# A change to a kernel

A Trainium2 kernel in Tile for eight cores. Each change is traced through the code before it is run; then its result is given, and at the end why.

## The inputs

From the reference program:

~~~python
kernel_name = 'mk_sandwich_d1_jaxref_r4_cc52a4'
_drawn_inputs = setup_float32
def setup_float32(seed: int=0):
    np.random.seed(seed)
    _w = jnp.asarray
    def _L0_attn_setup():
        import jax, jax.numpy as jnp
        import numpy as np
        import math
        D_MODEL = 256
        NUM_HEADS = 16
        key = jax.random.key(0)
        k1, k2, k3 = jax.random.split(key, 3)
        B, S = (2, 512)
        x = jax.random.normal(k1, (B, S, D_MODEL), dtype=jnp.float32)
        W_kqv = jax.random.normal(k2, (D_MODEL, 3 * D_MODEL), dtype=jnp.float32) * (1.0 / math.sqrt(D_MODEL))
        m = jax.random.normal(k3, (NUM_HEADS, 1, 1), dtype=jnp.float32)
        return {'x': x, 'W_kqv': W_kqv, 'm': m}
    _L0_attn_in = _L0_attn_setup()
    def _L0_ffn_setup():
        import jax, jax.numpy as jnp
        import numpy as np
        D_IN, D_HID = (256, 1024)
        def _ternary(key, shape):
            return jax.random.randint(key, shape, -1, 2).astype(jnp.float32)
        def _tlin(x, w, s):
            return jnp.einsum('bsi,oi->bso', x, w) * s
        key = jax.random.key(0)
        ks = jax.random.split(key, 12)
        inv = lambda fan: 1.0 / np.sqrt(fan).astype(np.float32)
        return {'x': jax.random.normal(ks[0], (4, 512, D_IN), dtype=jnp.float32), 'w1_w': _ternary(ks[1], (D_HID, D_IN)), 'w1_s': jax.random.uniform(ks[2], (D_HID,), dtype=jnp.float32) * inv(D_IN), 'w2_w': _ternary(ks[3], (D_HID, D_IN)), 'w2_s': jax.random.uniform(ks[4], (D_HID,), dtype=jnp.float32) * inv(D_IN), 'h1_w': _ternary(ks[5], (D_HID, D_HID)), 'h1_s': jax.random.uniform(ks[6], (D_HID,), dtype=jnp.float32) * inv(D_HID), 'h2_w': _ternary(ks[7], (D_HID, D_HID)), 'h2_s': jax.random.uniform(ks[8], (D_HID,), dtype=jnp.float32) * inv(D_HID), 'w3_w': _ternary(ks[9], (D_IN, D_HID)), 'w3_s': jax.random.uniform(ks[10], (D_IN,), dtype=jnp.float32) * inv(D_HID)}
    _L0_ffn_in = _L0_ffn_setup()
    _d = {'L0_attn_x': _L0_attn_in['x'], 'L0_attn_W_kqv': _L0_attn_in['W_kqv'], 'L0_attn_m': _L0_attn_in['m'], 'L0_ffn_w1_w': _L0_ffn_in['w1_w'], 'L0_ffn_w1_s': _L0_ffn_in['w1_s'], 'L0_ffn_w2_w': _L0_ffn_in['w2_w'], 'L0_ffn_w2_s': _L0_ffn_in['w2_s'], 'L0_ffn_h1_w': _L0_ffn_in['h1_w'], 'L0_ffn_h1_s': _L0_ffn_in['h1_s'], 'L0_ffn_h2_w': _L0_ffn_in['h2_w'], 'L0_ffn_h2_s': _L0_ffn_in['h2_s'], 'L0_ffn_w3_w': _L0_ffn_in['w3_w'], 'L0_ffn_w3_s': _L0_ffn_in['w3_s']}
    _x0 = _d['L0_attn_x']
    _d['L0_attn_x'] = jax.random.normal(jax.random.fold_in(jax.random.key(0), 1), (2, 2048, 256), dtype=_x0.dtype)
    del _x0
    return _d
def setup_float32(seed=0):
    import zlib
    import numpy as np
    out = dict(_drawn_inputs(seed))
    spreads = {}
    factors = {}
    for name, (base, spread) in spreads.items():
        noise = np.random.default_rng([zlib.crc32(name.encode()), seed]).standard_normal(out[name].shape)
        drawn = base * np.exp(spread * noise) if base else spread * noise
        out[name] = jnp.asarray(drawn.astype(out[name].dtype))
    for name, factor in factors.items():
        out[name] = (out[name] * factor).astype(out[name].dtype)
    return out
def setup_inputs():
    return {k: jnp.asarray(v).astype(jnp.bfloat16) for k, v in setup_float32(0).items()}
~~~

## The kernel

This version passes the check below.

~~~python
import contextlib
import numpy as np
import ml_dtypes
import concourse.bass as bass
from concourse import mybir
BF = mybir.dt.bfloat16
F32 = mybir.dt.float32
I32 = mybir.dt.int32
ALU = mybir.AluOpType
ACT = mybir.ActivationFunctionType
EPS = 1e-5
S = 2048
D = 256
H = 16
HID = 1024
NT = 4
def input_shard_spec():
    return {"L0_attn_x": ("core_a", None, None)}
def _tables():
    bf = ml_dtypes.bfloat16
    aug_k = np.zeros((128, 512), np.float32)
    n = np.arange(512)
    for a in range(4):
        aug_k[32 * a + 16] = n % 128
        aug_k[32 * a + 17] = n - n % 128
        aug_k[32 * a + 20] = 1.0
    aug_q = np.zeros((4, 128, 512), np.float32)
    strip = np.zeros((4, 128, 32), np.float32)
    for i in range(4):
        q = 4 * n + i
        for a in range(4):
            aug_q[i, 32 * a + 18] = q % 128
            aug_q[i, 32 * a + 19] = q - q % 128
        k_l = np.arange(128)[:, None]
        r = np.arange(32)[None, :]
        strip[i] = np.where(k_l <= 4 * r + i, 0.0, -1.0e30)
    sel = np.zeros((128, 3), np.float32)
    for a in range(4):
        sel[32 * a + 16 : 32 * a + 18, 0] = 1.0
        sel[32 * a + 18 : 32 * a + 20, 1] = 1.0
        sel[32 * a + 17, 2] = 1.0
    ident = np.eye(128, dtype=np.float32)
    return aug_k.astype(bf), aug_q.astype(bf), strip.astype(bf), sel, ident.astype(bf)
def kernel(tc, ins, outs):
    nc = tc.nc
    aug_k_np, aug_q_np, strip_np, sel_np, ident_np = _tables()
    aug_k_d = nc.inline_tensor(aug_k_np, name="aug_k_d")
    aug_q_d = nc.inline_tensor(aug_q_np, name="aug_q_d")
    strip_d = nc.inline_tensor(strip_np, name="strip_d")
    sel_d = nc.inline_tensor(sel_np, name="sel_d")
    ident_d = nc.inline_tensor(ident_np, name="ident_d")
    x = ins["L0_attn_x"]
    w_kqv = ins["L0_attn_W_kqv"]
    m_in = ins["L0_attn_m"]
    out = outs[0]
    groups = [list(range(8))]
    pid_a = nc.scalar.partition_id() % 4
    pid_p = nc.gpsimd.partition_id() % 4
    PE = mybir.EngineType.PE
    AC = mybir.EngineType.Activation
    with contextlib.ExitStack() as st:
        const = st.enter_context(tc.sbuf_pool(name="const", bufs=1))
        stat = st.enter_context(tc.sbuf_pool(name="stat", bufs=6))
        work = st.enter_context(tc.sbuf_pool(name="work", bufs=2))
        ppool = st.enter_context(tc.sbuf_pool(name="ppool", bufs=2))
        ps_s = st.enter_context(tc.psum_pool(name="ps_s", bufs=1))
        ps_o = st.enter_context(tc.psum_pool(name="ps_o", bufs=1))
        ps_m = st.enter_context(tc.psum_pool(name="ps_m", bufs=2))
        xk = [const.tile([128, 4, D], BF, name=f"xk{n}") for n in range(4)]
        xq = const.tile([128, NT, D], BF, name="xq")
        wsb = const.tile([128, 2, 3 * D], BF, name="wsb")
        ident = const.tile([128, 128], BF, name="ident")
        aug_k = const.tile([128, 512], BF, name="aug_k")
        aug_q = const.tile([128, 512], BF, name="aug_q")
        strip = const.tile([128, 32], BF, name="strip")
        sel = const.tile([128, 3], F32, name="sel")
        mt = const.tile([128, 4], BF, name="mt")
        def load_xk(n):
            nc.sync.dma_start(
                out=xk[n][:], in_=x[0, 512 * n : 512 * (n + 1), :].rearrange("(j p) d -> p j d", p=128)
            )
        load_xk(0)
        xq_src = x[0].rearrange("(t r i) d -> i r t d", t=NT, r=128, i=4)
        nc.scalar.dma_start(out=xq[:], in_=xq_src[bass.ds(pid_a, 1)].rearrange("o r t d -> (o r) t d"))
        nc.sync.dma_start(out=wsb[:], in_=w_kqv[:, :].rearrange("(c p) n -> p c n", p=128))
        nc.sync.dma_start(out=ident[:], in_=ident_d[:, :])
        nc.gpsimd.dma_start(out=sel[:], in_=sel_d[:, :])
        nc.vector.memset(mt[:], 0.0)
        m_v = m_in[:, :, :].rearrange("(g a) b c -> a (b c) g", a=4)
        for a in range(4):
            nc.gpsimd.dma_start(out=mt[32 * a + 16 : 32 * a + 20, :], in_=m_v[a].broadcast_to([4, 4]))
        nc.gpsimd.dma_start(out=aug_q[:], in_=aug_q_d[bass.ds(pid_p, 1)].rearrange("o p n -> (o p) n"))
        nc.gpsimd.dma_start(out=strip[:], in_=strip_d[bass.ds(pid_p, 1)].rearrange("o p n -> (o p) n"))
        nc.sync.dma_start(out=aug_k[:], in_=aug_k_d[:, :])
        load_xk(1)
        def load_t(name, rows, cols):
            w = ins[name]
            t_ = const.tile([128, cols // 128, rows], BF, name=name + "_T")
            nc.sync.dma_start_transpose(out=t_[:], in_=w[:, :])
            return t_
        def load_s(name, rows):
            sb = const.tile([128, rows], BF, name=name + "_b")
            nc.gpsimd.dma_start(out=sb[:], in_=ins[name][:].unsqueeze(0).broadcast_to([128, rows]))
            return sb
        h1t = load_t("L0_ffn_h1_w", HID, HID)
        load_xk(2)
        load_xk(3)
        w1t = load_t("L0_ffn_w1_w", HID, D)
        w2t = load_t("L0_ffn_w2_w", HID, D)
        h2t = load_t("L0_ffn_h2_w", HID, HID)
        w3t = load_t("L0_ffn_w3_w", D, HID)
        s_h1 = load_s("L0_ffn_h1_s", HID)
        s_w1 = load_s("L0_ffn_w1_s", HID)
        s_w2 = load_s("L0_ffn_w2_s", HID)
        s_h2 = load_s("L0_ffn_h2_s", HID)
        s_w3 = load_s("L0_ffn_w3_s", D)
        def fold_scale(eng, wt, sb, chunks):
            for c in range(chunks):
                eng.tensor_tensor(out=wt[:, c, :], in0=wt[:, c, :], in1=sb[:], op=ALU.mult)
        neg_half = const.tile([128, 4], F32, name="neg_half")
        nc.gpsimd.memset(neg_half[:], -0.5)
        kcol = const.tile([128, 4, 4], F32, name="kcol")
        qcol = const.tile([128, 4], F32, name="qcol")
        cneg = const.tile([128, 4], F32, name="cneg")
        wkp = const.tile([128, 2, H, 32], BF, name="wkp")
        wqp = const.tile([128, 2, H, 32], BF, name="wqp")
        va = const.tile([128, 16, H, 17], BF, name="va")
        nc.vector.memset(wkp[:], 0.0)
        nc.vector.memset(wqp[:], 0.0)
        nc.gpsimd.memset(va[:, :, :, 16:17], 1.0)
        pdiag = {}
        for n in (3, 2):
            for b in range(2):
                t_ = const.tile([128, n, 4, 128], BF, name=f"pdiag{n}_{b}")
                nc.gpsimd.memset(t_[:], 0.0)
                pdiag[n, b] = t_
        for c in range(2):
            nc.vector.tensor_copy(
                out=wkp[:, c, :, 0:16], in_=wsb[:, c, 0:256].rearrange("p (h e) -> p h e", e=16)
            )
            nc.vector.tensor_scalar(
                out=wqp[:, c, :, 0:16], in0=wsb[:, c, 256:512].rearrange("p (h e) -> p h e", e=16),
                scalar1=1.0 / 16.0, scalar2=None, op0=ALU.mult,
            )
        nc.vector.tensor_scalar(out=qcol[:], in0=mt[:], scalar1=sel[:, 0:1], scalar2=None, op0=ALU.mult)
        nc.vector.tensor_scalar(out=cneg[:], in0=mt[:], scalar1=0.0, scalar2=-1.0, op0=ALU.max, op1=ALU.mult)
        nc.vector.tensor_scalar(out=cneg[:], in0=cneg[:], scalar1=sel[:, 1:2], scalar2=None, op0=ALU.mult)
        for n in range(4):
            nc.vector.scalar_tensor_tensor(
                out=kcol[:, n, :], in0=sel[:, 2:3].broadcast_to([128, 4]), scalar=512.0 * n, in1=cneg[:],
                op0=ALU.mult, op1=ALU.add,
            )
        def rstd_of(mv, n):
            r = stat.tile([128, 4], F32, name="rstd")
            nc.vector.tensor_scalar(out=r[:, 0:n], in0=mv, scalar1=EPS, scalar2=None, op0=ALU.add)
            nc.gpsimd.tensor_tensor(out=r[:, 0:n], in0=r[:, 0:n], in1=neg_half[:, 0:n], op=ALU.pow)
            return r
        def normalize(src, name, eng):
            mv = stat.tile([128, 4, 2], F32, name="mv")
            for j in range(4):
                bs = stat.tile([128, 6], F32, name="bs")
                nc.vector.bn_stats(out=bs[:], in_=src[:, j, :])
                nc.vector.bn_aggr(out=mv[:, j, :], in_=bs[:])
            r = rstd_of(mv[:, :, 1], 4)
            xh = const.tile([128, 4, D], BF, name=name)
            for j in range(4):
                eng.tensor_scalar(
                    out=xh[:, j, :], in0=src[:, j, :], scalar1=mv[:, j, 0:1], scalar2=r[:, j : j + 1],
                    op0=ALU.subtract, op1=ALU.mult,
                )
            return xh
        def transposed(xh, name, copy):
            pst = ps_m.tile([128, 2, 512], BF, name="ps")
            for j in range(4):
                for c in range(2):
                    nc.tensor.transpose(
                        pst[:, c, 128 * j : 128 * (j + 1)], xh[:, j, 128 * c : 128 * (c + 1)], ident[:]
                    )
            xt = const.tile([128, 2, 512], BF, name=name)
            copy(out=xt[:], in_=pst[:])
            return xt
        ka, qa = {}, {}
        def project_strips(w, xt, g, out, col, aug):
            ps = ps_m.tile([128, 512], F32, name="ps")
            for c in range(2):
                nc.tensor.matmul(
                    ps[:], lhsT=w[:, c, 4 * g : 4 * g + 4, :], rhs=xt[:, c, :], start=(c == 0), stop=(c == 1)
                )
            nc.vector.scalar_tensor_tensor(
                out=out, in0=ps[:], scalar=col, in1=aug[:], op0=ALU.add, op1=ALU.add
            )
        def chunk_pieces(n, xh):
            hold = {}
            def tr():
                hold["xt"] = transposed(xh, f"xt{n}", nc.vector.tensor_copy)
                ka[n] = const.tile([128, 4, 512], BF, name=f"ka{n}")
            def k_piece(g):
                project_strips(wkp, hold["xt"], g, ka[n][:, g, :], kcol[:, n, g : g + 1], aug_k)
            def v_piece(jj):
                ps = ps_m.tile([128, 2, D], F32, name="ps")
                for u in range(2):
                    j = 2 * jj + u
                    for c in range(2):
                        nc.tensor.matmul(
                            ps[:, u, :], lhsT=hold["xt"][:, c, 128 * j : 128 * (j + 1)], rhs=wsb[:, c, 512:768],
                            start=(c == 0), stop=(c == 1),
                        )
                return lambda: nc.scalar.copy(
                    out=va[:, 4 * n + 2 * jj : 4 * n + 2 * jj + 2, :, 0:16],
                    in_=ps[:].rearrange("p u (h e) -> p u h e", e=16),
                )
            out = [(0.6, tr)]
            out += [(0.55, lambda g=g: k_piece(g)) for g in range(4)]
            out += [(0.55, lambda jj=jj: v_piece(jj)) for jj in range(2)]
            return out
        banks = []
        for t in range(NT):
            for s in range(t + 1):
                for h in range(H):
                    banks.append((t, s, h))
        units = []
        p_ = 0
        while p_ < len(banks):
            n = 3 if len(units) % 2 == 0 else 2
            units.append(banks[p_ : p_ + n])
            p_ += n
        NU = len(units)
        sps, pts, otile, attn = {}, {}, {}, {}
        def emit_qk(u):
            n = 3 if u % 2 == 0 else 2
            ps = ps_s.tile([128, n, 512], F32, name=f"s{n}")
            sps[u] = ps
            for kk in range(4):
                for b, (t, s, h) in enumerate(units[u]):
                    g, a = h // 4, h % 4
                    lo = 32 * kk if s == t else 0
                    nc.tensor.matmul(
                        ps[:, b, 128 * kk + lo : 128 * kk + 128],
                        lhsT=ka[s][32 * a : 32 * a + 21, g, 128 * kk : 128 * kk + 128],
                        rhs=qa[g][32 * a : 32 * a + 21, 128 * t + lo : 128 * t + 128],
                        start=True, stop=True,
                    )
        def strided(base, dims):
            return bass.AP(tensor=base.tensor, offset=base.offset, ap=[base.ap[0]] + dims)
        def emit_exp(u):
            n = 3 if u % 2 == 0 else 2
            ps = sps.pop(u)
            diag = [b for b, (t, s, h) in enumerate(units[u]) if s == t]
            full = [b for b, (t, s, h) in enumerate(units[u]) if s != t]
            src = {}
            if diag:
                d0, d1 = diag[0], diag[-1] + 1
                nd = d1 - d0
                base = ps[:, d0, 0:32]
                strips = strided(base, [[512, nd], [160, 4], [1, 32]])
                mk = strip[:].unsqueeze(1).unsqueeze(1).broadcast_to([128, nd, 4, 32])
                nc.vector.tensor_tensor(out=strips, in0=strips, in1=mk, op=ALU.add)
                pd = pdiag[n, (u // 2) % 2]
                for b in diag:
                    src[b] = pd
            if full:
                f0, f1 = full[0], full[-1] + 1
                pt = ppool.tile([128, n, 4, 128], BF, name=f"pt{n}")
                for b in full:
                    src[b] = pt
                nc.scalar.activation(
                    out=pt[:, f0:f1].rearrange("p a k q -> p a (k q)"), in_=ps[:, f0:f1, :], func=ACT.Exp
                )
            if diag:
                for kk in range(4):
                    lo = 32 * kk
                    nc.scalar.activation(
                        out=pd[:, d0:d1, kk, lo:128], in_=ps[:, d0:d1, 128 * kk + lo : 128 * kk + 128], func=ACT.Exp
                    )
            pts[u] = src
        def emit_pv(u):
            src = pts.pop(u)
            for b, (t, s, h) in enumerate(units[u]):
                first = s == 0 and h == 0
                if first:
                    otile[t] = ps_o.tile([128, H, 17], F32, name="o")
                for kk in range(4):
                    nc.tensor.matmul(
                        otile[t][:, h, :], lhsT=src[b][:, b, kk, :], rhs=va[:, 4 * s + kk, h, :],
                        start=(first and kk == 0), stop=(s == t and kk == 3), skip_group_check=True,
                    )
                if s == t and h == H - 1:
                    o = otile[t]
                    rec = stat.tile([128, H], F32, name="rec")
                    nc.vector.reciprocal(rec[:], o[:, :, 16])
                    at = const.tile([128, H, 16], F32, name=f"at{t}")
                    nc.vector.tensor_tensor(
                        out=at[:], in0=o[:, :, 0:16], in1=rec[:].unsqueeze(2).broadcast_to([128, H, 16]), op=ALU.mult
                    )
                    attn[t] = at
        def small_ln(src, dst, dt_):
            mv = stat.tile([128, 2], F32, name="mv1")
            bs = stat.tile([128, 6], F32, name="bs1")
            nc.vector.bn_stats(out=bs[:], in_=src)
            nc.vector.bn_aggr(out=mv[:], in_=bs[:])
            r = rstd_of(mv[:, 1:2], 1)
            y = work.tile([128, D], dt_, name=dst)
            nc.vector.tensor_scalar(
                out=y[:], in0=src, scalar1=mv[:, 0:1], scalar2=r[:, 0:1], op0=ALU.subtract, op1=ALU.mult
            )
            return y
        def ffn_pieces(t, cc, sem, mine, every):
            hold = {}
            def pre():
                atf = attn[t][:].rearrange("p h e -> p (h e)")
                lnx = small_ln(atf, "lnx", F32)
                x1 = work.tile([128, D], F32, name="x1")
                nc.vector.tensor_tensor(out=x1[:], in0=lnx[:], in1=xq[:, t, :], op=ALU.add)
                hold["x1"] = x1
                hold["xh"] = small_ln(x1[:], "xh1", BF)
            def tr():
                pst = ps_m.tile([128, 2, 128], BF, name="ps")
                for c in range(2):
                    nc.tensor.transpose(pst[:, c, :], hold["xh"][:, 128 * c : 128 * (c + 1)], ident[:])
                xt1 = work.tile([128, 2, 128], BF, name="xt1")
                nc.vector.tensor_copy(out=xt1[:], in_=pst[:])
                hold["xt"] = xt1
                hold["h0"] = work.tile([128, 8, 128], BF, name="h0")
            def l0_a(half):
                pa = ps_m.tile([128, 4, 128], F32, name="ps")
                hold["pa"] = pa
                for u in range(4):
                    mm = 4 * half + u
                    for c in range(2):
                        nc.tensor.matmul(
                            pa[:, u, :], lhsT=w1t[:, c, 128 * mm : 128 * (mm + 1)], rhs=hold["xt"][:, c, :],
                            start=(c == 0), stop=(c == 1),
                        )
            def l0_b(half):
                pa = hold["pa"]
                pb = ps_m.tile([128, 4, 128], F32, name="ps")
                for u in range(4):
                    mm = 4 * half + u
                    for c in range(2):
                        nc.tensor.matmul(
                            pb[:, u, :], lhsT=w2t[:, c, 128 * mm : 128 * (mm + 1)], rhs=hold["xt"][:, c, :],
                            start=(c == 0), stop=(c == 1),
                        )
                def act():
                    th = work.tile([128, 4, 128], F32, name="th")
                    nc.scalar.activation(out=th[:], in_=pa[:], func=ACT.Tanh, scale=0.5)
                    zz = work.tile([128, 4, 128], F32, name="zz")
                    nc.vector.scalar_tensor_tensor(
                        out=zz[:], in0=th[:], scalar=1.0, in1=pa[:], op0=ALU.add, op1=ALU.mult
                    )
                    nc.vector.scalar_tensor_tensor(
                        out=hold["h0"][:, 4 * half : 4 * half + 4, :], in0=zz[:], scalar=0.5, in1=pb[:],
                        op0=ALU.mult, op1=ALU.mult,
                    )
                return act
            def hidden(li, half, part):
                wt = (h1t, h2t)[li]
                src = hold[f"h{li}"]
                if part == 0:
                    hold["pp", half] = ps_m.tile([128, 4, 128], F32, name="ps")
                pp = hold["pp", half]
                for u in (2 * part, 2 * part + 1):
                    mm = 4 * half + u
                    for c in range(8):
                        nc.tensor.matmul(
                            pp[:, u, :], lhsT=wt[:, c, 128 * mm : 128 * (mm + 1)], rhs=src[:, c, :],
                            start=(c == 0), stop=(c == 7),
                        )
                if half == 1 and part == 1:
                    def act():
                        dst = work.tile([128, 8, 128], BF, name=f"h{li + 1}")
                        hold[f"h{li + 1}"] = dst
                        for hf in range(2):
                            nc.scalar.activation(
                                out=dst[:, 4 * hf : 4 * hf + 4, :], in_=hold["pp", hf][:], func=ACT.Gelu
                            )
                    return act
            def last():
                po = ps_m.tile([128, D], F32, name="ps")
                for c in range(8):
                    nc.tensor.matmul(
                        po[:], lhsT=hold["h2"][:, c, :], rhs=w3t[:, c, :], start=(c == 0), stop=(c == 7)
                    )
                l2 = small_ln(po[:], "l2", F32)
                nc.vector.tensor_tensor(out=mine[:], in0=l2[:], in1=hold["x1"][:], op=ALU.add)
                cc.remote_dma_broadcast_einops(every[:], mine[:], remote_sem=sem, repeat="R p f -> S p R f")
                cc.wait_inc(sem, 16, acquire=[every[:]])
                dst = out[:, :, :].rearrange("b (t r i) d -> t r b (i d)", t=NT, r=128, i=4)[t]
                nc.sync.dma_start(out=dst, in_=every[:].rearrange("r (b i) d -> r b (i d)", b=2))
            out_ = [(0.0, pre), (0.9, None), (0.15, tr), (0.4, None)]
            for half in range(2):
                out_ += [(0.55, lambda half=half: l0_a(half)), (0.55, lambda half=half: l0_b(half))]
            out_ += [(0.7, None)]
            for li in range(2):
                for half in range(2):
                    for part in range(2):
                        out_.append((1.05, lambda li=li, half=half, part=part: hidden(li, half, part)))
                out_ += [(0.7, None)]
            out_.append((1.05, last))
            return out_
        mines = [const.tile([128, D], BF, name=f"mine{t}") for t in range(NT)]
        everys = [const.tile([128, 8, D], BF, name=f"every{t}") for t in range(NT)]
        xhq = normalize(xq, "xhq", nc.vector)
        xh = {0: normalize(xk[0], "xh0", nc.vector)}
        filler = []
        pending = []
        def run_pending():
            while pending:
                pending.pop(0)()
        def fill(budget):
            while filler and budget > 0:
                cost, fn = filler.pop(0)
                budget -= cost
                if fn is not None:
                    later = fn()
                    if later is not None:
                        pending.append(later)
            return budget
        def unit_of(t):
            idx = max(i for i, b in enumerate(banks) if b[0] == t)
            return next(k for k, un in enumerate(units) if banks[idx] in un)
        with tc.manual_schedule(engines={PE, AC}):
            xqt = transposed(xhq, "xqt", nc.scalar.copy)
            for g in range(4):
                qa[g] = const.tile([128, 512], BF, name=f"qa{g}")
                project_strips(wqp, xqt, g, qa[g][:], qcol[:, g : g + 1], aug_q)
            for cost, fn in chunk_pieces(0, xh[0]):
                later = fn()
                if later is not None:
                    later()
            xh[1] = normalize(xk[1], "xh1k", nc.gpsimd)
            xh[2] = normalize(xk[2], "xh2k", nc.gpsimd)
            xh[3] = normalize(xk[3], "xh3k", nc.gpsimd)
            fold_scale(nc.vector, w1t, s_w1, 2)
            fold_scale(nc.vector, w2t, s_w2, 2)
            fold_scale(nc.gpsimd, h1t, s_h1, 8)
            fold_scale(nc.gpsimd, h2t, s_h2, 8)
            fold_scale(nc.vector, w3t, s_w3, 8)
            filler += chunk_pieces(1, xh[1])
            filler += chunk_pieces(2, xh[2])
            filler += chunk_pieces(3, xh[3])
            coll = None
            emit_qk(0)
            emit_qk(1)
            emit_exp(0)
            bal = 0.0
            for u in range(1, NU + 1):
                if u < NU:
                    emit_exp(u)
                run_pending()
                if u + 1 < NU:
                    emit_qk(u + 1)
                emit_pv(u - 1)
                for t in range(NT - 1):
                    if u - 1 == unit_of(t):
                        if coll is None and t == 0:
                            pass
                        if t >= 0:
                            if coll is None:
                                coll = tc.collective(
                                    replica_groups=groups, shared_outs=[e[:] for e in everys], sems=NT
                                )
                                cc = st.enter_context(coll)
                            filler += ffn_pieces(t, cc, cc.sems[t], mines[t], everys[t])
                bal = min(fill(bal + 0.73), 0.73)
            run_pending()
            fill(1e9) if False else None
            while filler or pending:
                fill(0.01)
                run_pending()
            filler += ffn_pieces(NT - 1, cc, cc.sems[NT - 1], mines[NT - 1], everys[NT - 1])
            while filler or pending:
                fill(0.01)
                run_pending()
~~~

## The check

Each version is built for the chip and then run in the instruction-level simulator with its race detector on. The run must end, and the outputs must be finite and agree with the reference within bounds. A version can fail by a data race, a semaphore race, a deadlock, NaN or inf, wrong values, a read of memory that it has not written, or a refusal by the build. The simulator fills memory that was never written with NaN and refuses most reads of bytes that still belong to an earlier tile. Tile gives a tile its slot at its first write; tiles of one tag take their slots in the order in which the code first writes them, while other ready work may be reordered; a deadlock over slots is found when the kernel is built. The race detector takes semaphore waits and drains, with what follows from them, as order. Queue order serves between TensorE's matmuls and transposes, except in the row-tile case below; on another engine it does not order a compute instruction's write after an earlier compute instruction's read, whatever the distance. It also counts as data races, when nothing orders them, two engines on one PSUM bank and 32-partition quadrant, reads included; two matmuls from different row tiles of one tiling mode into one bank and quadrant; and two Pool instructions in which different Q7 cores both read or both write the same 16 partitions, the cores being counted from each operand's start partition. A wait on an engine's compute instruction covers its earlier compute instructions. Most reads of SBUF or PSUM bytes last written under another tensor's name are refused, padding included.

## Change 1, to the kernel above

~~~diff
--- before.py
+++ after.py
@@ -54,8 +54,8 @@
     m_in = ins["L0_attn_m"]
     out = outs[0]
     groups = [list(range(8))]
-    pid_a = nc.scalar.partition_id() % 4
     pid_p = nc.gpsimd.partition_id() % 4
+    pid_t = nc.tensor.partition_id() % 4
     PE = mybir.EngineType.PE
     AC = mybir.EngineType.Activation
     with contextlib.ExitStack() as st:
@@ -75,24 +75,28 @@
         strip = const.tile([128, 32], BF, name="strip")
         sel = const.tile([128, 3], F32, name="sel")
         mt = const.tile([128, 4], BF, name="mt")
-        def load_xk(n):
-            nc.sync.dma_start(
+        neg_half = const.tile([128, 4], F32, name="neg_half")
+        nc.gpsimd.memset(neg_half[:], -0.5)
+        nc.vector.memset(mt[:], 0.0)
+        def load_xk(n, eng):
+            eng.dma_start(
                 out=xk[n][:], in_=x[0, 512 * n : 512 * (n + 1), :].rearrange("(j p) d -> p j d", p=128)
             )
-        load_xk(0)
-        xq_src = x[0].rearrange("(t r i) d -> i r t d", t=NT, r=128, i=4)
-        nc.scalar.dma_start(out=xq[:], in_=xq_src[bass.ds(pid_a, 1)].rearrange("o r t d -> (o r) t d"))
-        nc.sync.dma_start(out=wsb[:], in_=w_kqv[:, :].rearrange("(c p) n -> p c n", p=128))
+        load_xk(0, nc.sync)
+        nc.scalar.dma_start(out=wsb[:], in_=w_kqv[:, :].rearrange("(c p) n -> p c n", p=128))
         nc.sync.dma_start(out=ident[:], in_=ident_d[:, :])
-        nc.gpsimd.dma_start(out=sel[:], in_=sel_d[:, :])
-        nc.vector.memset(mt[:], 0.0)
+        nc.scalar.dma_start(out=sel[:], in_=sel_d[:, :])
         m_v = m_in[:, :, :].rearrange("(g a) b c -> a (b c) g", a=4)
         for a in range(4):
-            nc.gpsimd.dma_start(out=mt[32 * a + 16 : 32 * a + 20, :], in_=m_v[a].broadcast_to([4, 4]))
+            (nc.gpsimd, nc.sync)[a % 2].dma_start(
+                out=mt[32 * a + 16 : 32 * a + 20, :], in_=m_v[a].broadcast_to([4, 4])
+            )
         nc.gpsimd.dma_start(out=aug_q[:], in_=aug_q_d[bass.ds(pid_p, 1)].rearrange("o p n -> (o p) n"))
+        nc.sync.dma_start(out=aug_k[:], in_=aug_k_d[:, :])
         nc.gpsimd.dma_start(out=strip[:], in_=strip_d[bass.ds(pid_p, 1)].rearrange("o p n -> (o p) n"))
-        nc.sync.dma_start(out=aug_k[:], in_=aug_k_d[:, :])
-        load_xk(1)
+        load_xk(1, nc.sync)
+        load_xk(2, nc.sync)
+        load_xk(3, nc.sync)
         def load_t(name, rows, cols):
             w = ins[name]
             t_ = const.tile([128, cols // 128, rows], BF, name=name + "_T")
@@ -100,62 +104,45 @@
             return t_
         def load_s(name, rows):
             sb = const.tile([128, rows], BF, name=name + "_b")
-            nc.gpsimd.dma_start(out=sb[:], in_=ins[name][:].unsqueeze(0).broadcast_to([128, rows]))
+            nc.sync.dma_start(out=sb[:], in_=ins[name][:].unsqueeze(0).broadcast_to([128, rows]))
             return sb
-        h1t = load_t("L0_ffn_h1_w", HID, HID)
-        load_xk(2)
-        load_xk(3)
+        s_h1 = load_s("L0_ffn_h1_s", HID)
+        s_h2 = load_s("L0_ffn_h2_s", HID)
         w1t = load_t("L0_ffn_w1_w", HID, D)
         w2t = load_t("L0_ffn_w2_w", HID, D)
+        h1t = load_t("L0_ffn_h1_w", HID, HID)
         h2t = load_t("L0_ffn_h2_w", HID, HID)
         w3t = load_t("L0_ffn_w3_w", D, HID)
-        s_h1 = load_s("L0_ffn_h1_s", HID)
         s_w1 = load_s("L0_ffn_w1_s", HID)
         s_w2 = load_s("L0_ffn_w2_s", HID)
-        s_h2 = load_s("L0_ffn_h2_s", HID)
         s_w3 = load_s("L0_ffn_w3_s", D)
-        def fold_scale(eng, wt, sb, chunks):
-            for c in range(chunks):
-                eng.tensor_tensor(out=wt[:, c, :], in0=wt[:, c, :], in1=sb[:], op=ALU.mult)
-        neg_half = const.tile([128, 4], F32, name="neg_half")
-        nc.gpsimd.memset(neg_half[:], -0.5)
+        def fold_scale(eng, wt, sb, lo, hi):
+            eng.tensor_tensor(
+                out=wt[:, lo:hi, :], in0=wt[:, lo:hi, :],
+                in1=sb[:].unsqueeze(1).broadcast_to([128, hi - lo, sb.shape[1]]), op=ALU.mult,
+            )
         kcol = const.tile([128, 4, 4], F32, name="kcol")
         qcol = const.tile([128, 4], F32, name="qcol")
         cneg = const.tile([128, 4], F32, name="cneg")
+        qaug = const.tile([128, 4, 512], BF, name="qaug")
         wkp = const.tile([128, 2, H, 32], BF, name="wkp")
         wqp = const.tile([128, 2, H, 32], BF, name="wqp")
         va = const.tile([128, 16, H, 17], BF, name="va")
         nc.vector.memset(wkp[:], 0.0)
         nc.vector.memset(wqp[:], 0.0)
-        nc.gpsimd.memset(va[:, :, :, 16:17], 1.0)
+        nc.vector.memset(va[:, :, :, 16:17], 1.0)
         pdiag = {}
         for n in (3, 2):
             for b in range(2):
                 t_ = const.tile([128, n, 4, 128], BF, name=f"pdiag{n}_{b}")
-                nc.gpsimd.memset(t_[:], 0.0)
+                nc.vector.memset(t_[:], 0.0)
                 pdiag[n, b] = t_
-        for c in range(2):
-            nc.vector.tensor_copy(
-                out=wkp[:, c, :, 0:16], in_=wsb[:, c, 0:256].rearrange("p (h e) -> p h e", e=16)
-            )
-            nc.vector.tensor_scalar(
-                out=wqp[:, c, :, 0:16], in0=wsb[:, c, 256:512].rearrange("p (h e) -> p h e", e=16),
-                scalar1=1.0 / 16.0, scalar2=None, op0=ALU.mult,
-            )
-        nc.vector.tensor_scalar(out=qcol[:], in0=mt[:], scalar1=sel[:, 0:1], scalar2=None, op0=ALU.mult)
-        nc.vector.tensor_scalar(out=cneg[:], in0=mt[:], scalar1=0.0, scalar2=-1.0, op0=ALU.max, op1=ALU.mult)
-        nc.vector.tensor_scalar(out=cneg[:], in0=cneg[:], scalar1=sel[:, 1:2], scalar2=None, op0=ALU.mult)
-        for n in range(4):
-            nc.vector.scalar_tensor_tensor(
-                out=kcol[:, n, :], in0=sel[:, 2:3].broadcast_to([128, 4]), scalar=512.0 * n, in1=cneg[:],
-                op0=ALU.mult, op1=ALU.add,
-            )
         def rstd_of(mv, n):
             r = stat.tile([128, 4], F32, name="rstd")
             nc.vector.tensor_scalar(out=r[:, 0:n], in0=mv, scalar1=EPS, scalar2=None, op0=ALU.add)
             nc.gpsimd.tensor_tensor(out=r[:, 0:n], in0=r[:, 0:n], in1=neg_half[:, 0:n], op=ALU.pow)
             return r
-        def normalize(src, name, eng):
+        def normalize(src, name, engs):
             mv = stat.tile([128, 4, 2], F32, name="mv")
             for j in range(4):
                 bs = stat.tile([128, 6], F32, name="bs")
@@ -164,52 +151,64 @@
             r = rstd_of(mv[:, :, 1], 4)
             xh = const.tile([128, 4, D], BF, name=name)
             for j in range(4):
-                eng.tensor_scalar(
+                engs[j].tensor_scalar(
                     out=xh[:, j, :], in0=src[:, j, :], scalar1=mv[:, j, 0:1], scalar2=r[:, j : j + 1],
                     op0=ALU.subtract, op1=ALU.mult,
                 )
             return xh
-        def transposed(xh, name, copy):
-            pst = ps_m.tile([128, 2, 512], BF, name="ps")
-            for j in range(4):
-                for c in range(2):
-                    nc.tensor.transpose(
-                        pst[:, c, 128 * j : 128 * (j + 1)], xh[:, j, 128 * c : 128 * (c + 1)], ident[:]
-                    )
-            xt = const.tile([128, 2, 512], BF, name=name)
-            copy(out=xt[:], in_=pst[:])
-            return xt
-        ka, qa = {}, {}
-        def project_strips(w, xt, g, out, col, aug):
-            ps = ps_m.tile([128, 512], F32, name="ps")
-            for c in range(2):
-                nc.tensor.matmul(
-                    ps[:], lhsT=w[:, c, 4 * g : 4 * g + 4, :], rhs=xt[:, c, :], start=(c == 0), stop=(c == 1)
-                )
-            nc.vector.scalar_tensor_tensor(
-                out=out, in0=ps[:], scalar=col, in1=aug[:], op0=ALU.add, op1=ALU.add
-            )
+        ka, qa, xt = {}, {}, {}
         def chunk_pieces(n, xh):
             hold = {}
             def tr():
-                hold["xt"] = transposed(xh, f"xt{n}", nc.vector.tensor_copy)
+                pst = ps_m.tile([128, 2, 512], BF, name="ps")
+                xt[n] = const.tile([128, 2, 512], BF, name=f"xt{n}")
                 ka[n] = const.tile([128, 4, 512], BF, name=f"ka{n}")
+                for c in range(2):
+                    for j in range(4):
+                        nc.tensor.transpose(
+                            pst[:, c, 128 * j : 128 * (j + 1)], xh[:, j, 128 * c : 128 * (c + 1)], ident[:]
+                        )
+                nc.vector.tensor_copy(out=xt[n][:, 0, :], in_=pst[:, 0, :])
+                return lambda: nc.scalar.copy(out=xt[n][:, 1, :], in_=pst[:, 1, :])
+            def q_piece():
+                ps = ps_m.tile([128, 4, 128], F32, name="ps")
+                qa[n] = const.tile([128, 4, 128], BF, name=f"qa{n}")
+                xv = xt[n][:].rearrange("p c (r i) -> p c r i", i=4)
+                for g in range(4):
+                    for c in range(2):
+                        nc.tensor.matmul(
+                            ps[:, g, :], lhsT=wqp[:, c, 4 * g : 4 * g + 4, :],
+                            rhs=xv[:, c, :, bass.ds(pid_t, 1)].rearrange("p r o -> p (r o)"),
+                            start=(c == 0), stop=(c == 1),
+                        )
+                nc.vector.tensor_tensor(
+                    out=qa[n][:], in0=ps[:], in1=qaug[:, :, 128 * n : 128 * (n + 1)], op=ALU.add
+                )
             def k_piece(g):
-                project_strips(wkp, hold["xt"], g, ka[n][:, g, :], kcol[:, n, g : g + 1], aug_k)
+                ps = ps_m.tile([128, 512], F32, name="ps")
+                for c in range(2):
+                    nc.tensor.matmul(
+                        ps[:], lhsT=wkp[:, c, 4 * g : 4 * g + 4, :], rhs=xt[n][:, c, :],
+                        start=(c == 0), stop=(c == 1),
+                    )
+                nc.vector.scalar_tensor_tensor(
+                    out=ka[n][:, g, :], in0=ps[:], scalar=kcol[:, n, g : g + 1], in1=aug_k[:],
+                    op0=ALU.add, op1=ALU.add,
+                )
             def v_piece(jj):
                 ps = ps_m.tile([128, 2, D], F32, name="ps")
                 for u in range(2):
                     j = 2 * jj + u
                     for c in range(2):
                         nc.tensor.matmul(
-                            ps[:, u, :], lhsT=hold["xt"][:, c, 128 * j : 128 * (j + 1)], rhs=wsb[:, c, 512:768],
+                            ps[:, u, :], lhsT=xt[n][:, c, 128 * j : 128 * (j + 1)], rhs=wsb[:, c, 512:768],
                             start=(c == 0), stop=(c == 1),
                         )
                 return lambda: nc.scalar.copy(
                     out=va[:, 4 * n + 2 * jj : 4 * n + 2 * jj + 2, :, 0:16],
                     in_=ps[:].rearrange("p u (h e) -> p u h e", e=16),
                 )
-            out = [(0.6, tr)]
+            out = [(0.6, tr), (0.55, q_piece)]
             out += [(0.55, lambda g=g: k_piece(g)) for g in range(4)]
             out += [(0.55, lambda jj=jj: v_piece(jj)) for jj in range(2)]
             return out
@@ -237,7 +236,7 @@
                     nc.tensor.matmul(
                         ps[:, b, 128 * kk + lo : 128 * kk + 128],
                         lhsT=ka[s][32 * a : 32 * a + 21, g, 128 * kk : 128 * kk + 128],
-                        rhs=qa[g][32 * a : 32 * a + 21, 128 * t + lo : 128 * t + 128],
+                        rhs=qa[t][32 * a : 32 * a + 21, g, lo:128],
                         start=True, stop=True,
                     )
         def strided(base, dims):
@@ -400,8 +399,25 @@
             return out_
         mines = [const.tile([128, D], BF, name=f"mine{t}") for t in range(NT)]
         everys = [const.tile([128, 8, D], BF, name=f"every{t}") for t in range(NT)]
-        xhq = normalize(xq, "xhq", nc.vector)
-        xh = {0: normalize(xk[0], "xh0", nc.vector)}
+        xh = {0: normalize(xk[0], "xh0", [nc.vector] * 4)}
+        for c in range(2):
+            nc.scalar.activation(
+                out=wqp[:, c, :, 0:16], in_=wsb[:, c, 256:512].rearrange("p (h e) -> p h e", e=16),
+                func=ACT.Copy, scale=1.0 / 16.0,
+            )
+            nc.scalar.copy(out=wkp[:, c, :, 0:16], in_=wsb[:, c, 0:256].rearrange("p (h e) -> p h e", e=16))
+        nc.vector.tensor_scalar(out=qcol[:], in0=mt[:], scalar1=sel[:, 0:1], scalar2=None, op0=ALU.mult)
+        nc.vector.tensor_scalar(out=cneg[:], in0=mt[:], scalar1=0.0, scalar2=-1.0, op0=ALU.max, op1=ALU.mult)
+        nc.vector.tensor_scalar(out=cneg[:], in0=cneg[:], scalar1=sel[:, 1:2], scalar2=None, op0=ALU.mult)
+        for n in range(4):
+            nc.vector.scalar_tensor_tensor(
+                out=kcol[:, n, :], in0=sel[:, 2:3].broadcast_to([128, 4]), scalar=512.0 * n, in1=cneg[:],
+                op0=ALU.mult, op1=ALU.add,
+            )
+        for g in range(4):
+            nc.vector.tensor_scalar(
+                out=qaug[:, g, :], in0=aug_q[:], scalar1=qcol[:, g : g + 1], scalar2=None, op0=ALU.add
+            )
         filler = []
         pending = []
         def run_pending():
@@ -419,56 +435,76 @@
         def unit_of(t):
             idx = max(i for i, b in enumerate(banks) if b[0] == t)
             return next(k for k, un in enumerate(units) if banks[idx] in un)
+        def now(piece):
+            later = piece[1]()
+            if later is not None:
+                later()
+        ccs = []
+        done_proj = [0]
+        def counted(pieces):
+            def wrap(fn):
+                def run():
+                    done_proj[0] += 1
+                    return fn()
+                return run
+            return [(c, wrap(fn)) for c, fn in pieces]
+        def proj_left():
+            return 24 - done_proj[0]
+        def start_ffn(t):
+            if not ccs:
+                coll = tc.collective(replica_groups=groups, shared_outs=[e[:] for e in everys], sems=NT)
+                ccs.append(st.enter_context(coll))
+            cc = ccs[0]
+            return ffn_pieces(t, cc, cc.sems[t], mines[t], everys[t])
         with tc.manual_schedule(engines={PE, AC}):
-            xqt = transposed(xhq, "xqt", nc.scalar.copy)
-            for g in range(4):
-                qa[g] = const.tile([128, 512], BF, name=f"qa{g}")
-                project_strips(wqp, xqt, g, qa[g][:], qcol[:, g : g + 1], aug_q)
-            for cost, fn in chunk_pieces(0, xh[0]):
-                later = fn()
-                if later is not None:
-                    later()
-            xh[1] = normalize(xk[1], "xh1k", nc.gpsimd)
-            xh[2] = normalize(xk[2], "xh2k", nc.gpsimd)
-            xh[3] = normalize(xk[3], "xh3k", nc.gpsimd)
-            fold_scale(nc.vector, w1t, s_w1, 2)
-            fold_scale(nc.vector, w2t, s_w2, 2)
-            fold_scale(nc.gpsimd, h1t, s_h1, 8)
-            fold_scale(nc.gpsimd, h2t, s_h2, 8)
-            fold_scale(nc.vector, w3t, s_w3, 8)
-            filler += chunk_pieces(1, xh[1])
-            filler += chunk_pieces(2, xh[2])
-            filler += chunk_pieces(3, xh[3])
-            coll = None
+            c0 = chunk_pieces(0, xh[0])
+            now(c0[0])
+            now(c0[1])
+            now(c0[2])
+            now(c0[3])
             emit_qk(0)
+            now(c0[4])
+            now(c0[5])
             emit_qk(1)
+            now(c0[6])
+            now(c0[7])
+            xq_src = x[0].rearrange("(t r i) d -> i r t d", t=NT, r=128, i=4)
+            for n in range(1, 4):
+                xh[n] = normalize(xk[n], f"xh{n}", [nc.gpsimd] * 4)
+            nc.gpsimd.dma_start(out=xq[:], in_=xq_src[bass.ds(pid_p, 1)].rearrange("o r t d -> (o r) t d"))
+            fold_scale(nc.vector, w1t, s_w1, 0, 2)
+            fold_scale(nc.vector, w2t, s_w2, 0, 2)
+            for c in range(4):
+                fold_scale(nc.vector, h1t, s_h1, c, c + 1)
+            for c in range(4, 8):
+                fold_scale(nc.gpsimd, h1t, s_h1, c, c + 1)
+            for c in range(8):
+                fold_scale(nc.gpsimd, h2t, s_h2, c, c + 1)
+            fold_scale(nc.vector, w3t, s_w3, 0, 8)
+            for n in range(1, 4):
+                filler += counted(chunk_pieces(n, xh[n]))
             emit_exp(0)
             bal = 0.0
             for u in range(1, NU + 1):
                 if u < NU:
                     emit_exp(u)
                 run_pending()
+                need = units[u + 1][-1][0] if u + 1 < NU else 0
+                while need not in ka or proj_left() > 8 * (3 - need):
+                    fill(0.01)
+                    run_pending()
                 if u + 1 < NU:
                     emit_qk(u + 1)
                 emit_pv(u - 1)
                 for t in range(NT - 1):
                     if u - 1 == unit_of(t):
-                        if coll is None and t == 0:
-                            pass
-                        if t >= 0:
-                            if coll is None:
-                                coll = tc.collective(
-                                    replica_groups=groups, shared_outs=[e[:] for e in everys], sems=NT
-                                )
-                                cc = st.enter_context(coll)
-                            filler += ffn_pieces(t, cc, cc.sems[t], mines[t], everys[t])
-                bal = min(fill(bal + 0.73), 0.73)
+                        filler += start_ffn(t)
+                bal = min(fill(bal + 0.8), 0.8)
             run_pending()
-            fill(1e9) if False else None
             while filler or pending:
                 fill(0.01)
                 run_pending()
-            filler += ffn_pieces(NT - 1, cc, cc.sems[NT - 1], mines[NT - 1], everys[NT - 1])
+            filler += start_ffn(NT - 1)
             while filler or pending:
                 fill(0.01)
                 run_pending()
~~~

### Trace

1. The diff, hunk by hunk.
 - `pid_a` goes; `pid_t = nc.tensor.partition_id() % 4` comes.
 - Loads: `xk`, `wsb`, `sel`, `mt`, `aug_k` and the scale rows change queue; `neg_half` and the `mt` memset move up; the early `xq` load goes.
 - `fold_scale` takes a chunk range with a broadcast operand; `qaug` [128,4,512] BF is new; the `va` and `pdiag` memsets move to VectorE.
 - `transposed` and `project_strips` go. `tr` now writes `xt[n]` in two halves, one deferred. `q_piece` is new (tag `ps`, tile `qa[n]`).
 - `emit_qk` reads `qa[t][..., g, lo:128]`.
 - `wqp` and `wkp` are filled by ScalarE; `qcol`, `cneg` and `kcol` move down and `qaug` is built.
 - The prologue interleaves `now(...)` with `emit_qk`. `xq` is loaded later on GpSimd. The loop gains `need` and `proj_left`, and the budget becomes 0.8.

2. Loads. `mt` is zeroed by `nc.vector.memset(mt[:], 0.0)` before the four DMAs to partitions 16..19, 48..51, 80..83 and 112..115. These are disjoint slices, and Tile makes each wait for the memset. A plain DMA may be issued from SP, ACT or GpSimd, and none of the moved loads casts. `xq` is written before `pre` is traced, so its reader in `x1` has a writer.

3. `qaug`. Each row is `aug_q + qcol[:, g]`, all four `g` are written before the first `q_piece`, and `qcol` precedes it. The old form added the column and then the table to PSUM; the new one rounds the sum to bf16 first. Rows 18 and 19 have `qcol` zero, because `sel[:,0]` is nonzero only on rows 16 and 17; rows 16 and 17 have zero `aug_q`, so nothing mixes. Integers up to 127 and multiples of 128 up to 1920 are exact in bf16. The values close.

4. `q_piece` shapes. `xv[:, c, :, bass.ds(pid_t, 1)]` gives 128 columns at step 4, tokens 512n + 4r + i. The older `xq` view `(t r i)` gives 512t + 4r + i, so `qa[t]` holds the same queries. The table's column 128n + r gives q = 4(128n + r) + i, which agrees. The output [128,4,128] fp32 is 2048 bytes, one bank. Its four groups open and close in turn, so a later `start` clears bits only after the earlier group has closed.

5. PSUM space: `s3` 3 banks, `s2` 2, `o` 1, `ps` 2, in all 8. The `pst` tile is 2 x 512 x 2 = 2048 bytes, one bank, read by VectorE and ScalarE; Tile orders a pair of engines on one bank. No conflict remains there.

6. Prologue. `now(c0[0])` runs `tr` and then at once its returned `scalar.copy` of `xt[0][:, 1, :]`, and only then does `now(c0[1])` read both halves. `emit_qk(0)` covers h = 0..2, hence g = 0, after k pieces 0 and 1. `emit_qk(1)` covers h = 3 and 4, hence g = 0 and 1. Every operand is present.

7. The `need` loop. Each chunk has 1 + 1 + 4 + 2 = 8 pieces, so the counter is 24. For need 0 the test is 24 > 24, false, and `ka` has 0. For need 1 it runs until 16 remain, for need 3 until 0. The projection pieces stand ahead of any FFN piece in `filler`, so each trip advances the count and the loop ends. In this loop each `fill(0.01)` runs one piece and `run_pending()` follows, so the deferred half is emitted before the next piece.

8. Does the caller of `fill` at the end of each trip keep that order? The line is `bal = min(fill(bal + 0.8), 0.8)`. Trip u = 1: `bal` is 0.0. `need` comes from `units[2]`, banks 5..7, all with t = 0 since t = 0 owns banks 0..15; the loop of step 7 runs nothing. `fill(0.8)` pops `(0.6, tr)` of chunk 1. `tr` emits eight transposes and `nc.vector.tensor_copy(out=xt[n][:, 0, :], ...)`, and returns the lambda that copies `xt[n][:, 1, :]`. The wrapper `counted` passes it on, and `fill` does `pending.append(later)` without calling it.

9. The budget is now 0.2. The condition `while filler and budget > 0` holds, so `(0.55, q_piece)` is popped in the same call. Its matmul with c = 1 takes `rhs=xv[:, 1, ...]`, that is `xt[1][:, 1, :]`. The only writer of that half is the lambda still in `pending`; it is emitted at u = 2 by `run_pending()`. Could Tile supply the order? It derives dependencies from accesses as they are traced, so the later ScalarE write becomes a write after this read and waits for it. The matmul therefore stays ahead of that write.

10. What do those bytes hold? `xt1` is a `const` tile with its own name, and no earlier instruction writes columns 512..1023 of it. The matmul therefore reads never-written memory, which the simulator has filled with NaN. Were the read let through, `qa[1]` would be NaN, and scores of query tile t = 1 would carry it. Budget -0.35 ends the call after `q_piece`; the k pieces of chunk 1 come after `run_pending`, so they see a full `xt[1]`.

11. The other places, briefly. `tr` holds one `ps` slot and `q_piece` the other; the deferred copy reads `pst` and frees it at u = 2 before a third `ps` tile is needed, so no slot cycle arises here. The folds with a broadcast `in1` stay inside [128, hi-lo, rows], and all their operands lie in SBUF, which GpSimd may read. The final FFN path keeps its semaphores, one per t.

12. Weighing. The build shows no plain refusal. The read of step 9 happens on every schedule, since 0.6 is below 0.8 and the order of tracing is fixed in Python. It precedes any comparison of values. The NaN it would bring is a consequence of the same read, so an unwritten read is the first fault to expect, with NaN as the nearest alternative label.

Verdict before the run: it reads memory that it has not written, or goes out of bounds (chance of passing: 4 in 100).

### Result

The version read memory that it had not written, or went out of bounds.

~~~text
concourse.bass_interp.WorkerFailure: Worker process crashed during simulation: 1 (exit code 1), 2 (exit code 1), 3 (exit code 1), 4 (exit code 1), 5 (exit code 1), 6 (exit code 1), 7 (exit code 1), 8 (exit code 1)
Worker 1 raised RuntimeError: Attempt to read data for sbuf tensor xt1_426 (id: 79) accessed memory that's uninitialized
(The other workers' errors are in this exception's `raised`, and on stderr.)
~~~

## Trying a fix

Steps 8 to 10 found this fault: `xt1_426` is most likely the `const` tile `xt1`, whose second half `q_piece` reads while its copy waits in `pending`. The repair emits that copy inside `tr`, so that no budget in `fill` can separate them; this also covers chunks 2 and 3.

~~~diff
--- before.py
+++ after.py
@@ -170,5 +170,5 @@
                         )
                 nc.vector.tensor_copy(out=xt[n][:, 0, :], in_=pst[:, 0, :])
-                return lambda: nc.scalar.copy(out=xt[n][:, 1, :], in_=pst[:, 1, :])
+                nc.scalar.copy(out=xt[n][:, 1, :], in_=pst[:, 1, :])
             def q_piece():
                 ps = ps_m.tile([128, 4, 128], F32, name="ps")
~~~

Both halves of every `xt[n]` are now written before any later piece reads them. The copy moves ahead of the next `emit_exp` in the fixed ScalarE order and waits for transposes traced before it. A slot cycle would need two undrained `v_piece` tiles before `tr`, thus a budget above 1.1, while this phase starts at 0.8 or less. Later chunks and the FFN remain unseen in the simulator, so a second fault hidden by the early stop is the main risk. Chance of passing: 85 in 100.

The patched version passed the check.

The passing run confirms that tracing the second-half copy inside `tr` removes the unwritten read, in the simulator only, since the patched version was not run on a chip. The patch cures the fault. It keeps the two-engine split and gives up deferring the ScalarE copy past the next `emit_exp`. The code shows no other place to mend: chunks 1 to 3 share this `tr`.

## Why change 1 failed

The rule comes from the code and the check: Tile orders accesses as they are traced, so a write traced after a read waits for it and cannot feed it. Before the change `transposed` copied the whole tile at once; chunk 0 still escaped, since `now` calls the lambda immediately. A chip would be harmed: it would multiply whatever SBUF held there into `qa[1]`, giving wrong scores for query tile 1, with no checker to stop it (not run).

The trace in hindsight. The verdict before the run was right, by the real cause. Steps 8 to 10 decided it, and their budget arithmetic holds. Recounts agree: 8 pieces a chunk, 24 in all, 16 left for need 1, PSUM 3 + 2 + 1 + 2 = 8 banks.

Step 1 is false in one place: `xk` and `aug_k` do not change queue, since both are issued on `nc.sync` before and after the change and only their place in the order moves; nothing in the verdict rests on this. Step 10 is wrong that `xt1` has a name of its own: `tr` in `ffn_pieces` gives a `work` tile the name `xt1` too. That tile is written whole before it is read, and the pass after a change to the `const` tile's copy alone shows which one was meant. Step 7 holds, and step 8 is right that its loop runs nothing at u = 1, because `units[2]` is all t = 0, which recounts as banks 5..7. The first result settles the doubt of step 9 about Tile supplying the order. The patched version's pass bears out steps 4 and 5, and step 11 on the folds and the final FFN path, for the simulator only; it does not test what step 11 says of the deferred copy's slot, since that copy is no longer deferred.

To carry over. When a change defers a write in a work queue, or adds a piece to a queue whose items may return deferred writes, trace whether one budgeted call can pop both the item and the new reader before the deferred write is emitted.
